# A change to a kernel

A Trainium2 kernel in Tile. Each change is traced through the code before it is run; then its result is given, and at the end why.

## The inputs

From the reference program:

~~~python
kernel_name = 'mk_flamingo_gated_d1_seqx_r4_b375f2'
~~~

The reference program's inputs, by name, type and shape:

~~~text
x: float32 [4, 512, 512]
ctx_1024: float32 [4, 512, 256]
g_xattn: float32 [1]
g_ffn: float32 [1]
L0_xattn_in_proj_w: float32 [512, 256]
L0_xattn_conv_w: float32 [512, 4]
L0_xattn_conv_b: float32 [512]
L0_xattn_x_proj_w: float32 [48, 512]
L0_xattn_dt_proj_w: float32 [512, 16]
L0_xattn_dt_proj_b: float32 [512]
L0_xattn_A_log: float32 [512, 16]
L0_xattn_D: float32 [512]
L0_ffn_W1: float32 [7, 512, 512]
L0_ffn_Wg: float32 [7, 512, 512]
L0_ffn_W2: float32 [7, 512, 512]
L0_ffn_Ws1: float32 [512, 512]
L0_ffn_Wsg: float32 [512, 512]
L0_ffn_Ws2: float32 [512, 512]
L0_ffn_gate_w: float32 [512, 7]
L0_ffn_gate_b: float32 [7]
L0_ffn_biases: float32 [7]
~~~

## The kernel

This version passes the check below. Lines that stand in the diff are not repeated here, as marked.

~~~python
from contextlib import ExitStack
import concourse.bass as bass
import concourse.tile as tile
from concourse import mybir
from concourse.bass import ts
from concourse.masks import make_identity
from concourse._compat import with_exitstack
F32 = mybir.dt.float32
AF = mybir.ActivationFunctionType
ALU = mybir.AluOpType
AX = mybir.AxisListType
PSUM = bass.MemoryType.PSUM
DRAM = bass.MemoryType.DRAM
P = 128
NS = 16
DR = 16
DCONV = 4
NE = 7
TOPK = 3
EPS = 1e-5
NG = 2
I32 = mybir.dt.int32
CW, CB, DTB, DD, AL = 0, 4, 5, 6, 7
NPAR = 7 + NS
@with_exitstack
def gated_ssm_moe(
    ctx: ExitStack,
    tc: tile.TileContext,
    x: bass.AP,
    ctxT: bass.AP,
    g: bass.AP,
    in_wT: bass.AP,
    par: bass.AP,
    x_wT: bass.AP,
    dt_wT: bass.AP,
    w1: bass.AP,
    wg: bass.AP,
    w2: bass.AP,
    ws1: bass.AP,
    wsg: bass.AP,
    ws2: bass.AP,
    gate_w: bass.AP,
    gate_bb: bass.AP,
    out: bass.AP,
):
    nc = tc.nc
    B, L, D = x.shape
    NC = D // P
    NK = ctxT.shape[1] // P
    NX = DR + 2 * NS
    NFULL = L * TOPK // P + 1
    NSLOT = (L * TOPK + NE * (P - 1)) // P
    const = ctx.enter_context(tc.tile_pool(name="const", bufs=1))
    one = ctx.enter_context(tc.tile_pool(name="one", bufs=1))
    two = ctx.enter_context(tc.tile_pool(name="two", bufs=2))
    store = ctx.enter_context(tc.tile_pool(name="store", bufs=1, space=DRAM))
    wpool = ctx.enter_context(tc.tile_pool(name="weights", bufs=2))
    small = ctx.enter_context(tc.tile_pool(name="small", bufs=2))
    dram = ctx.enter_context(tc.tile_pool(name="dram", bufs=2, space=DRAM))
    ps_h = ctx.enter_context(tc.tile_pool(name="ps_h", bufs=1, space=PSUM))
    ps_o = ctx.enter_context(tc.tile_pool(name="ps_o", bufs=1, space=PSUM))
# ... lines 62 to 69 stand in the diff
    nc.sync.dma_start(x_w, x_wT.rearrange("(c p) k -> p c k", p=P))
    dt_w = const.tile([DR, D], F32, tag="dt_w", name="dt_w")
# ... lines 72 to 83 stand in the diff
        nc.gpsimd.memset(tie[:, e, 0:e], 1.0)
    before = const.tile([P, P], F32, tag="before", name="before")
    nc.gpsimd.memset(before, 1.0)
    nc.gpsimd.affine_select(
        before, before, pattern=[[1, P]], compare_op=ALU.is_gt, fill=0.0, base=0, channel_multiplier=-1
    )
    every = const.tile([P, P], F32, tag="every", name="every")
    nc.gpsimd.memset(every, 1.0)
    full_at = const.tile([P, NC], F32, tag="full_at", name="full_at")
    nc.gpsimd.iota(full_at, pattern=[[P, NC]], base=0, channel_multiplier=0,
                   allow_small_or_imprecise_dtypes=True)
    slot_no = const.tile([P, NSLOT], F32, tag="slot_no", name="slot_no")
    nc.gpsimd.iota(slot_no, pattern=[[1, NSLOT]], base=0, channel_multiplier=0,
                   allow_small_or_imprecise_dtypes=True)
# ... lines 98 to 271 stand in the diff
        bj = bp.unsqueeze(2).to_broadcast(full)
        be = bp.unsqueeze(3).to_broadcast(full)
        nc.vector.tensor_tensor(gt, bj, be, ALU.is_gt)
        nc.vector.tensor_tensor(eq, bj, be, ALU.is_equal)
        nc.vector.tensor_tensor(eq, eq, tie.unsqueeze(1).to_broadcast(full), ALU.mult)
# ... lines 277 to 296 stand in the diff
        nc.vector.tensor_tensor(
            filled,
            off[:, NC, :].unsqueeze(2).to_broadcast([P, NE, NC]),
            full_at.unsqueeze(1).to_broadcast([P, NE, NC]),
            ALU.is_gt,
        )
        tiles = tile_("tiles", [NE])
        nc.vector.tensor_reduce(tiles, filled, AX.X, ALU.add)
        upto = tile_("upto", [NE])
        nc.vector.tensor_tensor_scan(upto, every[:, 0:NE], tiles, 0.0, ALU.mult, ALU.add)
        nc.vector.tensor_tensor(tiles, upto, tiles, ALU.subtract)
        pos = tile_("pos", [NC, NE])
        nc.vector.tensor_tensor(pos, pc[:, 0], off[:, 0:NC, :], ALU.add)
# ... lines 310 to 333 stand in the diff
            slot_no.unsqueeze(2).to_broadcast([P, NSLOT, NE]),
            upto.unsqueeze(1).to_broadcast([P, NSLOT, NE]),
            ALU.is_ge,
        )
        expert = tile_("expert", [NSLOT])
        nc.vector.tensor_reduce(expert, past, AX.X, ALU.add)
# ... lines 340 to 473 stand in the diff
    import concourse.tile as _tile
    from concourse import mybir as _mybir
    from concourse.bass_utils import run_bass_kernel_spmd as _run
    a = {k: _np.asarray(v) for k, v in inputs.items()}
    pre = "L0_xattn_"
    nch = a[pre + "D"].shape[0]
    col = lambda v: v.reshape(nch, -1)
    par = _np.concatenate(
        [col(a[pre + k]) for k in ("conv_w", "conv_b", "dt_proj_b", "D", "A_log")], axis=1
    )
    par = par.reshape(nch // P, P, NPAR).transpose(1, 0, 2)
    f = "L0_ffn_"
    ins = [
        ("x", a["x"]),
        ("ctxT", a["ctx_1024"].transpose(0, 2, 1)),
        ("g", _np.stack([a["g_xattn"], a["g_ffn"]], axis=1)),
        ("in_wT", a[pre + "in_proj_w"].T),
        ("par", par),
        ("x_wT", a[pre + "x_proj_w"].T),
        ("dt_wT", a[pre + "dt_proj_w"].T),
        ("w1", a[f + "W1"]), ("wg", a[f + "Wg"]), ("w2", a[f + "W2"]),
        ("ws1", a[f + "Ws1"]), ("wsg", a[f + "Wsg"]), ("ws2", a[f + "Ws2"]),
        ("gate_w", a[f + "gate_w"]),
        ("gate_bb", _np.concatenate([a[f + "gate_b"], a[f + "biases"]])[None, :]),
    ]
    nc = _bacc.Bacc("TRN2", target_bir_lowering=False, num_devices=1)
    arrays, args = {}, []
    for name, v in ins:
        v = _np.ascontiguousarray(v)
        arrays[f"in_{name}_dram"] = v
        args.append(
            nc.dram_tensor(f"in_{name}_dram", v.shape, _mybir.dt.from_np(v.dtype), kind="ExternalInput").ap()
        )
    args.append(nc.dram_tensor("out_0_dram", a["x"].shape, _mybir.dt.float32, kind="ExternalOutput").ap())
    with _tile.TileContext(nc) as tc:
        gated_ssm_moe(tc, *args)
    r = _run(nc, [arrays], core_ids=[0])
    return r.results[0]["out_0_dram"]
~~~

## The check

Each version is built for the chip and then run in the instruction-level simulator with its race detector on. The run must end, and the outputs must be finite and agree with the reference within bounds. A version can fail by a data race, a semaphore race, a deadlock, NaN or inf, wrong values, a read of memory that it has not written, or a refusal by the build. The simulator fills memory that was never written with NaN and refuses most reads of bytes that still belong to an earlier tile. Tile gives a tile its slot at its first write; tiles of one tag take their slots in the order in which the code first writes them, while other ready work may be reordered; a deadlock over slots is found when the kernel is built.

## Change 1, to the kernel above

~~~diff
--- before.py
+++ after.py
@@ -62,8 +62,18 @@
     ps_t = ctx.enter_context(tc.tile_pool(name="ps_t", bufs=2, space=PSUM))
     ps_s = ctx.enter_context(tc.tile_pool(name="ps_s", bufs=1, space=PSUM))
     ps_a = ctx.enter_context(tc.tile_pool(name="ps_a", bufs=2, space=PSUM))
+    ctx.enter_context(tc.manual_schedule())
     in_w = const.tile([P, NK, D], F32, tag="in_w", name="in_w")
     nc.sync.dma_start(in_w, in_wT.rearrange("(k p) e -> p k e", p=P))
+    def load_ctx(b):
+        cT = one.tile([P, NK, L], F32, tag="cT", name=f"cT_{b}")
+        nc.sync.dma_start(cT, ctxT[b].rearrange("(k p) l -> p k l", p=P))
+        return cT
+    def load_x(b):
+        xx = two.tile([P, NC, D], F32, tag="xx", name=f"xx_{b}")
+        nc.sync.dma_start(xx, x[b].rearrange("(c p) d -> p c d", p=P))
+        return xx
+    ctxs, xxs = {0: load_ctx(0)}, {}
     pr = const.tile([P, NC, NPAR], F32, tag="pr", name="pr")
     nc.sync.dma_start(pr, par)
     x_w = const.tile([P, NC, NX], F32, tag="x_w", name="x_w")
@@ -72,12 +82,18 @@
     nc.sync.dma_start(dt_w, dt_wT)
     gs = const.tile([P, 2], F32, tag="gs", name="gs")
     nc.sync.dma_start(gs, g.to_broadcast([P, 2]))
+    xxs[0] = load_x(0)
     gw = const.tile([P, NC, NE], F32, tag="gw", name="gw")
-    gbb = const.tile([P, 2, NE], F32, tag="gbb", name="gbb")
+    nc.sync.dma_start(gw, gate_w.rearrange("(c p) e -> p c e", p=P))
+    gb = const.tile([NE, 1], F32, tag="gb", name="gb")
+    nc.sync.dma_start(gb, gate_bb[:, 0:NE].rearrange("o e -> e o"))
+    bias = const.tile([P, NE], F32, tag="bias", name="bias")
+    nc.sync.dma_start(bias, gate_bb[:, NE : 2 * NE].to_broadcast([P, NE]))
+    between = const.tile([P, 1], F32, tag="between", name="between")
+    mhalf = const.tile([P, NC], F32, tag="mhalf", name="mhalf")
+    nc.gpsimd.memset(mhalf, -0.5)
     ident = const.tile([P, P], F32, tag="ident", name="ident")
     make_identity(nc, ident)
-    mhalf = const.tile([P, NC], F32, tag="mhalf", name="mhalf")
-    nc.gpsimd.memset(mhalf, -0.5)
     tie = const.tile([P, NE, NE], F32, tag="tie", name="tie")
     nc.gpsimd.memset(tie, 0.0)
     for e in range(1, NE):
@@ -98,174 +114,193 @@
     choice = const.tile([P, TOPK], F32, tag="choice", name="choice")
     nc.gpsimd.iota(choice, pattern=[[1, TOPK]], base=0, channel_multiplier=0,
                    allow_small_or_imprecise_dtypes=True)
-    xs = store.tile([NSLOT * P, D], F32, tag="xs", name="xs")
+    xs = [store.tile([NSLOT * P, D], F32, tag=f"xs{k}", name=f"xs{k}") for k in range(2)]
     ys = store.tile([NSLOT * P, D], F32, tag="ys", name="ys")
     empty = two.tile([P, D], F32, tag="xn", bufs=NC, name="empty")
     nc.gpsimd.memset(empty, 0.0)
-    nc.scalar.dma_start(
-        xs.rearrange("(i p) d -> p i d", p=P), empty.unsqueeze(1).to_broadcast([P, NSLOT, D])
-    )
-    nc.scalar.dma_start(
-        ys[NFULL * P :, :].rearrange("(i p) d -> p i d", p=P),
-        empty.unsqueeze(1).to_broadcast([P, NSLOT - NFULL, D]),
-    )
+    def clear():
+        for dst, n in ((xs[0], 0), (ys, NFULL), (xs[1], 0)):
+            nc.sync.dma_start(
+                dst[n * P :, :].rearrange("(i p) d -> p i d", p=P),
+                empty.unsqueeze(1).to_broadcast([P, NSLOT - n, D]),
+            )
     tg = const.tile([P, 2], F32, tag="tg", name="tg")
     nc.scalar.activation(tg, gs, AF.Tanh)
     a_neg = const.tile([P, NC, NS], F32, tag="a_neg", name="a_neg")
     nc.scalar.activation(a_neg, pr[:, :, AL : AL + NS], AF.Exp)
     nc.vector.tensor_scalar(a_neg, a_neg, -1.0, None, ALU.mult)
-    def norm_stats(xx, what):
-        st = small.tile([P, NC, 6], F32, tag="st", name=f"st_{what}")
-        mv = small.tile([P, NC, 2], F32, tag=f"mv{what[0]}", name=f"mv_{what}")
-        for c in range(NC):
-            nc.vector.bn_stats(st[:, c, :], xx[:, c, :])
-            nc.vector.bn_aggr(mv[:, c, :], st[:, c, :])
+    def stats(st, mv, xx, c):
+        nc.vector.bn_stats(st[:, c, :], xx[:, c, :])
+        nc.vector.bn_aggr(mv[:, c, :], st[:, c, :])
+    def row_scale(mv, what):
         ve = small.tile([P, NC], F32, tag="ve", name=f"ve_{what}")
         nc.vector.tensor_scalar(ve, mv[:, :, 1], EPS, None, ALU.add)
         rstd = small.tile([P, NC], F32, tag=f"rstd{what[0]}", name=f"rstd_{what}")
         nc.gpsimd.tensor_tensor(rstd, ve, mhalf, ALU.pow)
-        return mv, rstd
-    def load(b):
-        cT = one.tile([P, NK, L], F32, tag="cT", name=f"cT_{b}")
-        nc.sync.dma_start(cT, ctxT[b].rearrange("(k p) l -> p k l", p=P))
-        xx = two.tile([P, NC, D], F32, tag="xx", name=f"xx_{b}")
-        nc.sync.dma_start(xx, x[b].rearrange("(c p) d -> p c d", p=P))
-        return cT, xx
-    def ssm(b, cT, xx, done):
-        mv, rstd = norm_stats(xx, f"z_{b}")
-        nmr = small.tile([P, NC], F32, tag="nmr", name=f"nmr_{b}")
+        nmr = small.tile([P, NC], F32, tag=f"nmr{what[0]}", name=f"nmr_{what}")
         nc.vector.scalar_tensor_tensor(nmr, mv[:, :, 0], -1.0, rstd, ALU.mult, ALU.mult)
+        return rstd, nmr
+    state = {}
+    def pre(b):
+        cT = ctxs.pop(b)
         u = one.tile([P, NC, L], F32, tag="u", name=f"u_{b}")
+        xcs = []
+        def silu(c):
+            nc.scalar.activation(u[:, c, :], xcs[c], AF.Silu)
         for c in range(NC):
-            pin = ps_s.tile([P, L], F32, tag="s", name=f"pin_{b}_{c}")
+            pin = spare(f"pin_{b}_{c}")
             for k in range(NK):
                 nc.tensor.matmul(pin, in_w[:, k, ts(c, P)], cT[:, k, :], start=(k == 0), stop=(k == NK - 1))
-            xp = two.tile([P, L + DCONV - 1], F32, tag="xp", name=f"xp_{b}_{c}")
-            nc.gpsimd.memset(xp[:, 0 : DCONV - 1], 0.0)
-            nc.scalar.copy(xp[:, DCONV - 1 :], pin)
             xc = two.tile([P, L], F32, tag="t", bufs=3, name=f"xc_{b}_{c}")
+            xcs.append(xc)
             last = CW + DCONV - 1
-            nc.vector.tensor_scalar(
-                xc, xp[:, DCONV - 1 :], pr[:, c, last : last + 1], pr[:, c, CB : CB + 1], ALU.mult, ALU.add
+            nc.scalar.activation(
+                xc, pin, AF.Identity, bias=pr[:, c, CB : CB + 1], scale=pr[:, c, last : last + 1]
             )
-            for k in range(DCONV - 1):
+            for k in range(1, DCONV):
                 nc.vector.scalar_tensor_tensor(
-                    xc, xp[:, k : k + L], pr[:, c, CW + k : CW + k + 1], xc, ALU.mult, ALU.add
+                    xc[:, k:], pin[:, 0 : L - k], pr[:, c, last - k : last - k + 1], xc[:, k:],
+                    ALU.mult, ALU.add,
                 )
-            nc.scalar.activation(u[:, c, :], xc, AF.Silu)
-            yield
-        pxd = ps_s.tile([P, L], F32, tag="s", name=f"pxd_{b}")
+            if c > 0:
+                silu(c - 1)
+            yield 2.3
+        silu(NC - 1)
+        pxd = spare(f"pxd_{b}")
         for c in range(NC):
             nc.tensor.matmul(pxd[:NX, :], x_w[:, c, :], u[:, c, :], start=(c == 0), stop=(c == NC - 1))
         xd = one.tile([NX, L], F32, tag="xd", name=f"xd_{b}")
         nc.scalar.copy(xd, pxd[:NX, :])
         rows = dram.tile([2, NS, L], F32, tag="rows", name=f"rows_{b}")
         nc.sync.dma_start(rows.rearrange("k n l -> (k n) l"), xd[DR:NX, :])
+        bcs = {0: load_bc(b, rows, 0), NG: load_bc(b, rows, NG)}
+        yield 2.0
         delta = one.tile([P, NC, L], F32, tag="delta", name=f"delta_{b}")
         y = one.tile([P, NC, L], F32, tag="y", name=f"y_{b}")
         z = [two.tile([P, NG, L], F32, tag="h", name=f"z_{b}_{i}") for i in range(NC // NG)]
         for c in range(NC):
-            pdt = ps_s.tile([P, L], F32, tag="s", name=f"pdt_{b}_{c}")
+            pdt = spare(f"pdt_{b}_{c}")
             nc.tensor.matmul(pdt, dt_w[:, ts(c, P)], xd[0:DR, :], start=True, stop=True)
-            nc.vector.tensor_scalar(delta[:, c, :], pdt, pr[:, c, DTB : DTB + 1], None, ALU.add)
-            zc = z[c // NG][:, c % NG, :]
-            nc.vector.scalar_tensor_tensor(zc, delta[:, c, :], -1.0, delta[:, c, :], ALU.mult, ALU.min)
-            nc.scalar.activation(zc, zc, AF.Exp)
-        yield
+            dtb = pr[:, c, DTB : DTB + 1]
+            nc.scalar.activation(z[c // NG][:, c % NG, :], pdt, AF.Abs, bias=dtb)
+            nc.scalar.activation(delta[:, c, :], pdt, AF.Relu, bias=dtb)
+            yield 1.0
+        for i in range(NC // NG):
+            nc.scalar.activation(z[i], z[i], AF.Exp, scale=-1.0)
+        yield 1.5
         for i in range(NC // NG):
             nc.scalar.activation(y[:, i * NG : (i + 1) * NG, :], z[i], AF.Ln, bias=1.0)
+        yield 1.0
         for c in range(NC):
             zc = z[c // NG][:, c % NG, :]
             wm = two.tile([P, L], F32, tag="t", bufs=3, name=f"wm_{b}_{c}")
-            nc.vector.tensor_scalar(wm, zc, 1.0, -1.0, ALU.add, ALU.add)
-            nc.vector.tensor_tensor(wm, zc, wm, ALU.subtract)
-            nc.vector.tensor_tensor(wm, wm, y[:, c, :], ALU.add)
-            nc.vector.scalar_tensor_tensor(delta[:, c, :], delta[:, c, :], 0.0, wm, ALU.max, ALU.add)
-            nc.vector.tensor_scalar(y[:, c, :], u[:, c, :], pr[:, c, DD : DD + 1], None, ALU.mult)
+            nc.vector.tensor_scalar(wm, zc, 1.0, None, ALU.add)
+            nc.vector.scalar_tensor_tensor(wm, wm, 1.0, zc, ALU.subtract, ALU.subtract)
+            nc.vector.tensor_tensor(wm, y[:, c, :], wm, ALU.subtract)
+            nc.vector.tensor_tensor(delta[:, c, :], delta[:, c, :], wm, ALU.add)
+            nc.scalar.activation(y[:, c, :], u[:, c, :], AF.Copy, scale=pr[:, c, DD : DD + 1])
             nc.vector.tensor_tensor(u[:, c, :], u[:, c, :], delta[:, c, :], ALU.mult)
-            yield
-        before_it = None
-        def in_turn(inst):
-            nonlocal before_it
-            if before_it is not None:
-                tc.add_manual_dep(
-                    inst.ins, before_it.ins.name,
-                    mybir.DependencyInfo(mybir.DependencyClass.NoSync, mybir.DependencyReason.DATA),
-                )
-            before_it = inst
+            yield 3.0
+        state[b] = u, delta, y, rows, bcs
+    def load_bc(b, rows, g0):
+        bc = two.tile([P, 2, NG, L], F32, tag="bc", name=f"bc_{b}_{g0}")
+        nc.sync.dma_start(bc, rows[:, g0 : g0 + NG, :].partition_broadcast(P))
+        return bc
+    def loop(b):
+        u, delta, y, rows, bcs = state[b]
+        szs, gates = [], []
         for g0 in range(0, NS, NG):
-            bc = two.tile([P, 2, NG, L], F32, tag="bc", name=f"bc_{b}_{g0}")
-            nc.sync.dma_start(bc, rows[:, g0 : g0 + NG, :].partition_broadcast(P))
+            bc = bcs.pop(g0)
             for c in range(NC):
                 who = f"{b}_{g0}_{c}"
                 h = two.tile([P, NG, L], F32, tag="h", name=f"h_{who}")
                 nc.gpsimd.tensor_tensor(
                     h, bc[:, 0], u[:, c, :].unsqueeze(1).to_broadcast([P, NG, L]), ALU.mult
                 )
+                if g0 + NG == NS and c > 0:
+                    gates.append((y[:, c - 1, :], szs[c - 1]))
+                    nc.gpsimd.tensor_tensor(y[:, c - 1, :], y[:, c - 1, :], szs[c - 1], ALU.mult)
                 for j in range(NG):
                     da = ps_a.tile([P, L], F32, tag="da", name=f"da_{who}_{j}")
                     nc.scalar.activation(
                         da, delta[:, c, :], AF.Exp, scale=a_neg[:, c, g0 + j : g0 + j + 1]
                     )
-                    in_turn(nc.vector.tensor_tensor_scan(h[:, j, :], da, h[:, j, :], 0.0, ALU.mult, ALU.add))
-                in_turn(nc.vector.tensor_tensor(h, h, bc[:, 1], ALU.mult))
+                    nc.vector.tensor_tensor_scan(h[:, j, :], da, h[:, j, :], 0.0, ALU.mult, ALU.add)
+                nc.vector.tensor_tensor(h, h, bc[:, 1], ALU.mult)
                 for j in range(NG):
-                    in_turn(nc.vector.tensor_tensor(y[:, c, :], y[:, c, :], h[:, j, :], ALU.add))
-                yield
-        for c in range(NC):
-            sz = two.tile([P, L], F32, tag="t", bufs=3, name=f"sz_{b}_{c}")
-            nc.scalar.activation(
-                sz, xx[:, c, :], AF.Silu, bias=nmr[:, c : c + 1], scale=rstd[:, c : c + 1]
-            )
-            nc.gpsimd.tensor_tensor(y[:, c, :], y[:, c, :], sz, ALU.mult)
-        yield
+                    nc.vector.tensor_tensor(y[:, c, :], y[:, c, :], h[:, j, :], ALU.add)
+                yield 5.0
+                if g0 == 8 and c == 0 and b + 1 < B:
+                    ctxs[b + 1] = load_ctx(b + 1)
+                if g0 == 10:
+                    if c == 0:
+                        st = small.tile([P, NC, 6], F32, tag="st", name=f"st_z_{b}")
+                        mv = small.tile([P, NC, 2], F32, tag="mvz", name=f"mv_z_{b}")
+                    stats(st, mv, xxs[b], c)
+                    if c == NC - 1:
+                        rstd, nmr = row_scale(mv, f"z_{b}")
+                if g0 == 12 and c == NC - 1:
+                    for k in range(NC):
+                        sz = two.tile([P, L], F32, tag="xn", bufs=NC, name=f"sz_{b}_{k}")
+                        szs.append(sz)
+                        nc.scalar.activation(
+                            sz, xxs[b][:, k, :], AF.Silu, bias=nmr[:, k : k + 1], scale=rstd[:, k : k + 1]
+                        )
+            if g0 + 2 * NG < NS:
+                bcs[g0 + 2 * NG] = load_bc(b, rows, g0 + 2 * NG)
+        nc.gpsimd.tensor_tensor(y[:, NC - 1, :], y[:, NC - 1, :], szs[NC - 1], ALU.mult)
+        state[b] = y
+    def post(b):
+        y, xx = state.pop(b), xxs[b]
+        st = small.tile([P, NC, 6], F32, tag="st", name=f"st_f_{b}")
+        mv = small.tile([P, NC, 2], F32, tag="mvf", name=f"mv_f_{b}")
         for t in range(NC):
-            pt = ps_s.tile([P, D], F32, tag="s", name=f"pt_{b}_{t}")
+            pt = spare(f"pt_{b}_{t}")
             for c in range(NC):
                 nc.tensor.transpose(pt[:, ts(c, P)], y[:, c, ts(t, P)], ident)
             nc.vector.scalar_tensor_tensor(xx[:, t, :], pt, tg[:, 0:1], xx[:, t, :], ALU.mult, ALU.add)
-        yield
-        mv2, rstd2 = norm_stats(xx, f"f_{b}")
+            stats(st, mv, xx, t)
+            yield 2.0
+        rstd, nmr = row_scale(mv, f"f_{b}")
         xnT = one.tile([P, NC, L], F32, tag="xnT", name=f"xnT_{b}")
         xns = []
         for t in range(NC):
             xn = two.tile([P, D], F32, tag="xn", bufs=NC, name=f"xn_{b}_{t}")
             xns.append(xn)
-            nc.vector.tensor_scalar(
-                xn, xx[:, t, :], mv2[:, t, 0:1], rstd2[:, t : t + 1], ALU.subtract, ALU.mult
+            nc.scalar.activation(
+                xn, xx[:, t, :], AF.Identity, bias=nmr[:, t : t + 1], scale=rstd[:, t : t + 1]
             )
-            pn = ps_s.tile([P, NC, P], F32, tag="s", name=f"pn_{b}_{t}")
+            pn = spare(f"pn_{b}_{t}").rearrange("p (c q) -> p c q", c=NC)
             for c in range(NC):
                 nc.tensor.transpose(pn[:, c, :], xn[:, ts(c, P)], ident)
             nc.scalar.copy(xnT[:, :, ts(t, P)], pn)
-            yield
-        done.append((xx, xnT, xns))
-    STEPS = 3 * NC + 1 + NC * NS // NG + 2
-    def route(b, xnT):
-        pg = ps_s.tile([P, NC, NE], F32, tag="s", name=f"pg_{b}")
+            yield 2.0
+        pl = spare(f"pl_{b}")
+        for c in range(NC):
+            nc.tensor.matmul(pl[:NE, :], gw[:, c, :], xnT[:, c, :], start=(c == 0), stop=(c == NC - 1))
+        lg = two.tile([P, L], F32, tag="t", bufs=3, name=f"lg_{b}")
+        nc.scalar.activation(lg[:NE, :], pl[:NE, :], AF.Identity, bias=gb)
+        yield 4.0
+        pg = spare(f"pg_{b}")[:, 0 : NC * NE].rearrange("p (t e) -> p t e", t=NC)
         for t in range(NC):
-            for c in range(NC):
-                nc.tensor.matmul(
-                    pg[:, t, :], xnT[:, c, ts(t, P)], gw[:, c, :], start=(c == 0), stop=(c == NC - 1)
-                )
+            nc.tensor.transpose(pg[:, t, :], lg[:NE, ts(t, P)], ident[:NE, :NE])
         def tile_(name, shape):
             return small.tile([P, *shape], F32, tag=name, name=f"{name}_{b}")
         def over_t(ap):
             return ap.unsqueeze(1).to_broadcast([P, NC, NE])
         def over_e(ap):
             return ap.unsqueeze(2).to_broadcast([P, NC, NE])
+        s = tile_("s", [NC])
+        nc.vector.tensor_reduce(s, pg, AX.X, ALU.max)
         pb = tile_("pb", [NC, NE])
-        nc.vector.tensor_tensor(pb, pg, over_t(gbb[:, 0, :]), ALU.add)
-        s = tile_("s", [NC])
-        nc.vector.tensor_reduce(s, pb, AX.X, ALU.max)
-        nc.vector.tensor_tensor(pb, pb, over_e(s), ALU.subtract)
+        nc.vector.tensor_tensor(pb, pg, over_e(s), ALU.subtract)
         nc.scalar.activation(pb, pb, AF.Exp)
         s2 = tile_("s2", [NC])
         nc.vector.tensor_reduce(s2, pb, AX.X, ALU.add)
         nc.vector.reciprocal(s2, s2)
         nc.vector.tensor_tensor(pb, pb, over_e(s2), ALU.mult)
         bp = tile_("bp", [NC, NE])
-        nc.vector.tensor_tensor(bp, pb, over_t(gbb[:, 1, :]), ALU.add)
+        nc.vector.tensor_tensor(bp, pb, over_t(bias), ALU.add)
         gt = tile_("gt", [NC, NE, NE])
         eq = tile_("eq", [NC, NE, NE])
         full = [P, NC, NE, NE]
@@ -277,20 +312,34 @@
         nc.vector.tensor_tensor(gt, gt, eq, ALU.add)
         rank = tile_("rank", [NC, NE])
         nc.vector.tensor_reduce(rank, gt, AX.X, ALU.add)
+        sel = tile_("sel", [NC, NE])
+        nc.vector.tensor_scalar(sel, rank, TOPK - 0.5, None, ALU.is_lt)
+        pc = spare(f"pc_{b}")[:, 0 : 2 * NC * NE].rearrange("p (k t e) -> p k t e", k=2, t=NC)
+        nc.tensor.matmul(pc[:, 0], before, sel, start=True, stop=True)
+        nc.tensor.matmul(pc[:, 1], every, sel, start=True, stop=True)
         we = tile_("we", [NC, NE])
-        nc.vector.scalar_tensor_tensor(we, rank, TOPK - 0.5, pb, ALU.is_lt, ALU.mult)
+        nc.vector.tensor_tensor(we, sel, pb, ALU.mult)
         s3 = tile_("s3", [NC])
         nc.vector.tensor_reduce(s3, we, AX.X, ALU.add)
         nc.vector.reciprocal(s3, s3)
         nc.vector.tensor_scalar(s3, s3, tg[:, 1:2], None, ALU.mult)
         nc.vector.tensor_tensor(we, we, over_e(s3), ALU.mult)
-        sel = tile_("sel", [NC, NE])
-        nc.vector.tensor_scalar(sel, rank, TOPK - 0.5, None, ALU.is_lt)
-        pc = ps_s.tile([P, 2, NC, NE], F32, tag="s", name=f"pc_{b}")
-        nc.tensor.matmul(pc[:, 0], before, sel, start=True, stop=True)
-        nc.tensor.matmul(pc[:, 1], every, sel, start=True, stop=True)
+        chosen = [P, NC, TOPK, NE]
+        eqk = tile_("eqk", [NC, TOPK, NE])
+        for t in range(NC):
+            nc.vector.tensor_tensor(
+                eqk[:, t],
+                rank[:, t, :].unsqueeze(1).to_broadcast([P, TOPK, NE]),
+                choice.unsqueeze(2).to_broadcast([P, TOPK, NE]),
+                ALU.is_equal,
+            )
+        pk = tile_("pk", [NC, TOPK, NE])
+        nc.vector.tensor_tensor(pk, eqk, we.unsqueeze(2).to_broadcast(chosen), ALU.mult)
+        wk = tile_("wk", [NC, TOPK])
+        nc.vector.tensor_reduce(wk, pk, AX.X, ALU.add)
         off = tile_("off", [NC + 1, NE])
         nc.vector.memset(off[:, 0, :], 0.0)
+        yield 7.0
         for t in range(NC):
             nc.vector.tensor_tensor(off[:, t + 1, :], off[:, t, :], pc[:, 1, t, :], ALU.add)
         filled = tile_("filled", [NE, NC])
@@ -310,24 +359,20 @@
         nc.vector.scalar_tensor_tensor(
             pos, tiles.unsqueeze(1).to_broadcast([P, NC, NE]), float(P), pos, ALU.mult, ALU.add
         )
-        chosen = [P, NC, TOPK, NE]
-        eqk = tile_("eqk", [NC, TOPK, NE])
-        for t in range(NC):
-            nc.vector.tensor_tensor(
-                eqk[:, t],
-                rank[:, t, :].unsqueeze(1).to_broadcast([P, TOPK, NE]),
-                choice.unsqueeze(2).to_broadcast([P, TOPK, NE]),
-                ALU.is_equal,
-            )
         pk = tile_("pk", [NC, TOPK, NE])
         nc.vector.tensor_tensor(pk, eqk, pos.unsqueeze(2).to_broadcast(chosen), ALU.mult)
         posk = tile_("posk", [NC, TOPK])
         nc.vector.tensor_reduce(posk, pk, AX.X, ALU.add)
         place = small.tile([P, NC, TOPK], I32, tag="place", name=f"place_{b}")
         nc.vector.tensor_copy(place, posk)
-        nc.vector.tensor_tensor(pk, eqk, we.unsqueeze(2).to_broadcast(chosen), ALU.mult)
-        wk = tile_("wk", [NC, TOPK])
-        nc.vector.tensor_reduce(wk, pk, AX.X, ALU.add)
+        for t in range(NC):
+            for k in range(TOPK):
+                put = nc.gpsimd.indirect_dma_start(
+                    xs[b % 2], bass.IndirectOffsetOnAxis(ap=place[:, t, k : k + 1], axis=0), xns[t], None
+                )
+                tc.declare_no_dep(put.ins, group=f"put_{b}", reason="places are all different")
+                tc.add_to_no_dep_group(f"put_{b}", put.ins)
+                nc.gpsimd.memset(between, 0.0)
         past = tile_("past", [NSLOT, NE])
         nc.vector.tensor_tensor(
             past,
@@ -340,134 +385,265 @@
         table = small.tile([P, NSLOT + 1], I32, tag="table", name=f"table_{b}")
         nc.vector.tensor_scalar(table[:, 0:NSLOT], expert, NE - 1.0, None, ALU.min)
         nc.vector.tensor_copy(table[:, NSLOT : NSLOT + 1], upto[:, NE - 1 : NE])
-        return place, wk, table
-    def gather_tokens(b, xns, place):
-        for t in range(NC):
-            for k in range(TOPK):
-                nc.gpsimd.indirect_dma_start(
-                    xs, bass.IndirectOffsetOnAxis(ap=place[:, t, k : k + 1], axis=0), xns[t], None
-                )
-    def load_expert(what, s1, sg, s2):
-        got = []
-        for tag, src in (("w1", s1), ("wg", sg), ("w2", s2)):
-            t = wpool.tile([P, NC, D], F32, tag=tag, name=f"{tag}_{what}")
-            nc.sync.dma_start(t, src)
-            got.append(t)
-        return got
-    def shared(b, xnT, xx, tick):
-        t1, tgw, t2 = load_expert(f"s{b}", *(w.rearrange("(c p) h -> p c h", p=P) for w in (ws1, wsg, ws2)))
-        hT = one.tile([P, NC, L], F32, tag="hTs", name=f"hTs_{b}")
-        for hc in range(NC):
-            p1 = ps_h.tile([P, L], F32, tag="p1", name=f"p1s_{b}_{hc}")
-            for c in range(NC):
-                nc.tensor.matmul(p1, t1[:, c, ts(hc, P)], xnT[:, c, :], start=(c == 0), stop=(c == NC - 1))
-            p2 = ps_h.tile([P, L], F32, tag="p2", name=f"p2s_{b}_{hc}")
-            for c in range(NC):
-                nc.tensor.matmul(p2, tgw[:, c, ts(hc, P)], xnT[:, c, :], start=(c == 0), stop=(c == NC - 1))
-            sg = two.tile([P, L], F32, tag="sg", name=f"sgs_{b}_{hc}")
-            nc.scalar.activation(sg, p1, AF.Silu)
-            nc.vector.tensor_tensor(hT[:, hc, :], sg, p2, ALU.mult)
-            tick()
-        for t in range(NC):
-            po = ps_o.tile([P, D], F32, tag="po", name=f"pos_{b}_{t}")
-            for hc in range(NC):
-                nc.tensor.matmul(po, hT[:, hc, ts(t, P)], t2[:, hc, :], start=(hc == 0), stop=(hc == NC - 1))
-            nc.vector.scalar_tensor_tensor(xx[:, t, :], po, tg[:, 1:2], xx[:, t, :], ALU.mult, ALU.add)
-    def turned(src, what):
-        pt = ps_t.tile([P, NC, P], F32, tag="pt", name=f"pt_{what}")
-        for c in range(NC):
-            nc.tensor.transpose(pt[:, c, :], src[:, ts(c, P)], ident)
-        t = two.tile([P, NC, P], F32, tag="turned", bufs=4, name=f"turned_{what}")
-        nc.scalar.copy(t, pt)
-        return t
-    def tile_in(b, i, table):
-        what = f"{b}_{i}"
+        yield 4.0
+        ready[b] = xnT, place, wk, table
+    ready = {}
+    front = True
+    n_spare = 0
+    def spare(name):
+        nonlocal n_spare
+        n_spare += 1
+        if front:
+            pool, tag = ((ps_s, "s"), (ps_h, "p1"), (ps_t, "pt"), (ps_h, "p2"), (ps_t, "pt"), (ps_o, "po"))[n_spare % 6]
+            return pool.tile([P, L], F32, tag=tag, name=name)
+        return ps_s.tile([P, L], F32, tag="s", name=name)
+    class Weights:
+        def __init__(self, what, src):
+            self.what, self.src, self.t = what, src, {}
+        def load(self, k, into=None):
+            t = into or wpool.tile([P, NC, D], F32, tag=f"w{k}", name=f"w{k}_{self.what}")
+            nc.sync.dma_start(t, self.src(k))
+            self.t[k] = t
+    def shared_weights(b):
+        return Weights(f"s{b}", lambda k: (ws1, wsg, ws2)[k].rearrange("(c p) h -> p c h", p=P))
+    def tile_weights(b, i, table):
         e = nc.values_load(
             table[0:1, i : i + 1], engines=[mybir.EngineType.SP], min_val=0, max_val=NE - 1,
             skip_runtime_bounds_check_because="a count of comparisons, cut off at NE - 1",
         )
-        xt = two.tile([P, D], F32, tag="xt", name=f"xt_{what}")
-        nc.sync.dma_start(xt, xs[ts(i, P), :])
-        t1, tgw, t2 = load_expert(
-            what, *(w[bass.ds(e, 1)].rearrange("o (c p) h -> p (o c) h", p=P) for w in (w1, wg, w2))
+        return Weights(
+            f"{b}_{i}", lambda k: (w1, wg, w2)[k][bass.ds(e, 1)].rearrange("o (c p) h -> p (o c) h", p=P)
         )
-        xT = turned(xt, f"x_{what}")
-        p1 = ps_h.tile([P, D], F32, tag="p1", name=f"p1_{what}")
+    def turn(src, what):
+        pt = ps_t.tile([P, NC, P], F32, tag="pt", name=f"pt_{what}")
         for c in range(NC):
-            nc.tensor.matmul(p1, xT[:, c, :], t1[:, c, :], start=(c == 0), stop=(c == NC - 1))
-        p2 = ps_h.tile([P, D], F32, tag="p2", name=f"p2_{what}")
+            nc.tensor.transpose(pt[:, c, :], src[:, ts(c, P)], ident)
+        return pt
+    def turned(pt, what):
+        t = two.tile([P, NC, P], F32, tag="turned", bufs=3, name=f"turned_{what}")
+        nc.scalar.copy(t, pt)
+        return t
+    def mm(pool, tag, name, lhs, rhs):
+        p = pool.tile([P, D], F32, tag=tag, name=name)
         for c in range(NC):
-            nc.tensor.matmul(p2, xT[:, c, :], tgw[:, c, :], start=(c == 0), stop=(c == NC - 1))
-        h = two.tile([P, D], F32, tag="sg", name=f"sg_{what}")
-        nc.scalar.activation(h, p1, AF.Silu)
-        nc.vector.tensor_tensor(h, h, p2, ALU.mult)
-        return b, i, h, t2
-    def tile_out(b, i, h, t2):
-        what = f"{b}_{i}"
-        hT = turned(h, f"h_{what}")
-        po = ps_o.tile([P, D], F32, tag="po", name=f"po_{what}")
-        for c in range(NC):
-            nc.tensor.matmul(po, hT[:, c, :], t2[:, c, :], start=(c == 0), stop=(c == NC - 1))
-        yo = two.tile([P, D], F32, tag="yo", name=f"yo_{what}")
-        nc.scalar.copy(yo, po)
-        nc.sync.dma_start(ys[ts(i, P), :], yo)
-    def rest(b, i, table, n):
+            nc.tensor.matmul(p, lhs(c), rhs(c), start=(c == 0), stop=(c == NC - 1))
+        return p
+    def rows_in(b, i):
+        xt = two.tile([P, D], F32, tag="xt", name=f"xt_{b}_{i}")
+        nc.sync.dma_start(xt, xs[b % 2][ts(i, P), :])
+        return xt
+    def rest(b, i, table, n, into):
         with tc.If(n > i):
-            tile_out(*tile_in(b, i, table))
+            what = f"{b}_{i}"
+            w = tile_weights(b, i, table)
+            for k in range(3):
+                w.load(k, into[k])
+            xT = turned(turn(rows_in(b, i), f"x_{what}"), f"x_{what}")
+            p1 = mm(ps_h, "p1", f"p1_{what}", lambda c: xT[:, c, :], lambda c: w.t[0][:, c, :])
+            p2 = mm(ps_h, "p2", f"p2_{what}", lambda c: xT[:, c, :], lambda c: w.t[1][:, c, :])
+            h = two.tile([P, D], F32, tag="sg", name=f"h_{what}")
+            nc.scalar.activation(h, p1, AF.Silu)
+            nc.vector.tensor_tensor(h, h, p2, ALU.mult)
+            hT = turned(turn(h, f"h_{what}"), f"h_{what}")
+            po = mm(ps_o, "po", f"po_{what}", lambda c: hT[:, c, :], lambda c: w.t[2][:, c, :])
+            yo = two.tile([P, D], F32, tag="yo", name=f"yo_{what}")
+            nc.scalar.copy(yo, po)
+            nc.sync.dma_start(ys[ts(i, P), :], yo)
             if i + 1 < NSLOT:
-                rest(b, i + 1, table, n)
+                rest(b, i + 1, table, n, into)
     def combine(b, xx, place, wk):
+        def add(t, k, got):
+            nc.vector.scalar_tensor_tensor(
+                xx[:, t, :], got, wk[:, t, k : k + 1], xx[:, t, :], ALU.mult, ALU.add
+            )
+            if k == TOPK - 1:
+                nc.sync.dma_start(out[b, ts(t, P), :], xx[:, t, :])
+        behind = []
         for t in range(NC):
             for k in range(TOPK):
                 got = two.tile([P, D], F32, tag="got", bufs=3, name=f"got_{b}_{t}_{k}")
                 nc.gpsimd.indirect_dma_start(
                     got, None, ys, bass.IndirectOffsetOnAxis(ap=place[:, t, k : k + 1], axis=0)
                 )
-                nc.vector.scalar_tensor_tensor(
-                    xx[:, t, :], got, wk[:, t, k : k + 1], xx[:, t, :], ALU.mult, ALU.add
-                )
-            nc.sync.dma_start(out[b, ts(t, P), :], xx[:, t, :])
-    TICKS = NC + NFULL - 1
-    cT, xx = load(0)
-    nc.sync.dma_start(gw, gate_w.rearrange("(c p) e -> p c e", p=P))
-    nc.sync.dma_start(gbb.rearrange("p k e -> p (k e)"), gate_bb.to_broadcast([P, 2 * NE]))
-    done = []
-    for _ in ssm(0, cT, xx, done):
-        pass
-    left = None
-    for b in range(B):
-        xx, xnT, xns = done.pop()
-        place, wk, table = route(b, xnT)
-        gather_tokens(b, xns, place)
-        if left is not None:
-            combine(*left)
-        following, ticks, taken = iter(()), 0, 0
-        if b + 1 < B:
-            following = ssm(b + 1, *load(b + 1), done)
-        def tick():
-            nonlocal ticks, taken
-            ticks += 1
-            while taken * TICKS < ticks * STEPS:
-                taken += 1
-                next(following, None)
-        shared(b, xnT, xx, tick)
-        pending = None
-        for i in range(NFULL):
-            got = tile_in(b, i, table)
-            if pending is not None:
-                tile_out(*pending)
-            pending = got
-            tick()
-        tile_out(*pending)
-        for _ in following:
-            pass
+                behind.append((t, k, got))
+                if len(behind) == 3:
+                    add(*behind.pop(0))
+                    yield
+        for a in behind:
+            add(*a)
+        if b + 2 < B:
+            xxs[b + 2] = load_x(b + 2)
+        yield
+    SLOT = 3.5
+    def experts(b, left):
+        xnT, place, wk, table = ready.pop(b)
+        xx = xxs[b]
+        ws = held.pop(b)
         n = nc.values_load(
             table[0:1, NSLOT : NSLOT + 1], min_val=0, max_val=NSLOT,
             skip_runtime_bounds_check_because="no more tiles than NSLOT can be in use",
         )
-        rest(b, NFULL, table, n)
-        left = b, xx, place, wk
-    combine(*left)
+        W = {-1: ws, 0: tile_weights(b, 0, table)}
+        for k in range(3):
+            W[0].load(k)
+        hTs = one.tile([P, NC, L], F32, tag="hTs", name=f"hTs_{b}")
+        xt, xT, hs, hT = {}, {}, {}, {}
+        prev = left if left is not None else iter(())
+        def others():
+            return 0.75 if next(prev, 0) is None else 0.0
+        def sgs(hc, p1):
+            sg = two.tile([P, L], F32, tag="sg", name=f"sgs_{b}_{hc}")
+            nc.scalar.activation(sg, p1, AF.Silu)
+            return sg
+        p2, sg = None, None
+        for hc in range(NC):
+            p1 = mm(ps_h, "p1", f"p1s_{b}_{hc}", lambda c: ws.t[0][:, c, ts(hc, P)], lambda c: xnT[:, c, :])
+            if p2 is not None:
+                nc.vector.tensor_tensor(hTs[:, hc - 1, :], sg, p2, ALU.mult)
+            yield SLOT, 0.7 + others()
+            sg = sgs(hc, p1)
+            p2 = mm(ps_h, "p2", f"p2s_{b}_{hc}", lambda c: ws.t[1][:, c, ts(hc, P)], lambda c: xnT[:, c, :])
+            yield SLOT, others()
+        W[1] = tile_weights(b, 1, table)
+        W[1].load(0)
+        W[1].load(1)
+        xt[0], xt[1] = rows_in(b, 0), rows_in(b, 1)
+        nc.vector.tensor_tensor(hTs[:, NC - 1, :], sg, p2, ALU.mult)
+        def second(t):
+            pos = mm(ps_o, "po", f"pos_{b}_{t}", lambda c: hTs[:, c, ts(t, P)], lambda c: ws.t[2][:, c, :])
+            if t == NC - 1:
+                W[1].load(2)
+            return pos
+        def sum_up(t, pos):
+            nc.vector.scalar_tensor_tensor(xx[:, t, :], pos, tg[:, 1:2], xx[:, t, :], ALU.mult, ALU.add)
+        pos = {}
+        pt = turn(xt[0], f"x_{b}_0")
+        ptx, pth, po = {}, {}, {}
+        xT[0] = turned(pt, f"x_{b}_0")
+        last_tile = NFULL - 1
+        for i in range(NFULL + 1):
+            real = i <= last_tile
+            if real:
+                what = f"{b}_{i}"
+                p1 = mm(ps_h, "p1", f"p1_{what}", lambda c: xT[i][:, c, :], lambda c: W[i].t[0][:, c, :])
+            if i - 2 in po:
+                yo = two.tile([P, D], F32, tag="yo", name=f"yo_{b}_{i - 2}")
+                nc.scalar.copy(yo, po.pop(i - 2))
+                nc.sync.dma_start(ys[ts(i - 2, P), :], yo)
+            if real and 2 <= i + 1 <= last_tile:
+                W[i + 1].load(2)
+            if i in (0, 1):
+                yield SLOT, others()
+                if i == 1:
+                    sum_up(1, pos[1])
+                pos[2 * i] = second(2 * i)
+            if real:
+                yield SLOT, others()
+            if real:
+                h = two.tile([P, D], F32, tag="sg", name=f"h_{what}")
+                nc.scalar.activation(h, p1, AF.Silu)
+                hs[i] = h
+                if i + 2 <= last_tile:
+                    W[i + 2] = tile_weights(b, i + 2, table)
+                    W[i + 2].load(0)
+            if i - 1 in hs:
+                pth[i - 1] = turn(hs.pop(i - 1), f"h_{b}_{i - 1}")
+            if i in (0, 1):
+                sum_up(2 * i, pos[2 * i])
+            if real:
+                p2 = mm(ps_h, "p2", f"p2_{what}", lambda c: xT[i][:, c, :], lambda c: W[i].t[1][:, c, :])
+                yield SLOT + 0.6, 0.2 + others()
+            if i - 1 in pth:
+                hT[i - 1] = turned(pth.pop(i - 1), f"h_{b}_{i - 1}")
+            if real:
+                nc.vector.tensor_tensor(hs[i], hs[i], p2, ALU.mult)
+                if i + 2 <= last_tile:
+                    W[i + 2].load(1)
+            if i + 1 <= last_tile:
+                pt = turn(xt.pop(i + 1), f"x_{b}_{i + 1}")
+                xT[i + 1] = turned(pt, f"x_{b}_{i + 1}")
+                if i + 2 <= last_tile:
+                    xt[i + 2] = rows_in(b, i + 2)
+            if i == 0:
+                pos[1] = second(1)
+            if i == 1:
+                pos[3] = second(3)
+                yield SLOT, others()
+                sum_up(3, pos[3])
+            if i - 1 in hT:
+                po[i - 1] = mm(
+                    ps_o, "po", f"po_{b}_{i - 1}", lambda c: hT[i - 1][:, c, :], lambda c: W[i - 1].t[2][:, c, :]
+                )
+            yield SLOT + 0.6, 0.7 + others()
+            if i == last_tile:
+                into = [
+                    wpool.tile([P, NC, D], F32, tag=f"w{k}", name=f"w{k}_r{b}") for k in range(3)
+                ]
+            if i == last_tile and b + 1 < B:
+                held[b + 1] = shared_weights(b + 1)
+                for k in range(2):
+                    held[b + 1].load(k)
+        i = last_tile
+        yo = two.tile([P, D], F32, tag="yo", name=f"yo_{b}_{i}")
+        nc.scalar.copy(yo, po.pop(i))
+        nc.sync.dma_start(ys[ts(i, P), :], yo)
+        if b + 1 < B:
+            held[b + 1].load(2)
+        for _ in prev:
+            pass
+        rest(b, NFULL, table, n, into)
+        lefts[b] = combine(b, xx, place, wk)
+    held, lefts = {}, {}
+    def ssm_line():
+        nonlocal clear
+        yield from pre(0)
+        clear()
+        held[0] = shared_weights(0)
+        for k in range(3):
+            held[0].load(k)
+        xxs[1] = load_x(1)
+        for b in range(B):
+            yield from loop(b)
+            a, z = post(b), pre(b + 1) if b + 1 < B else iter(())
+            while True:
+                d = next(a, None)
+                if d is None:
+                    break
+                yield d
+                d = next(z, None)
+                if d is not None:
+                    yield d
+            yield None
+            for d in z:
+                yield d
+    line = ssm_line()
+    tV = tP = 0.0
+    def advance_ssm():
+        nonlocal tV
+        d = next(line, 0)
+        if d:
+            tV += d
+        return d
+    while advance_ssm() is not None:
+        pass
+    left = None
+    for b in range(B):
+        front = False
+        tP = max(tP, tV)
+        for pe, dve in experts(b, left):
+            tP += pe
+            tV += dve
+            while tV < tP:
+                d = advance_ssm()
+                if d is None:
+                    break
+                if d == 0:
+                    break
+        while b + 1 < B and b + 1 not in ready:
+            advance_ssm()
+        left = lefts.pop(b)
+    for _ in left:
+        pass
 def kernel(**inputs):
     import numpy as _np
     import concourse.bacc as _bacc
~~~

### Trace

**1. Inventory.**
- `tc.manual_schedule()` is entered. `load_ctx`, `load_x` and early loads are added.
- `gbb` is replaced by `gb` [7,1] and `bias` [P,7]. `between` is new and `mhalf` moves.
- `xs` becomes two DRAM tiles, and clearing moves into `clear()` on sync.
- `norm_stats` splits into `stats` and `row_scale`.
- `ssm` splits into `pre`, `loop` and `post`. Conv reads PSUM directly, softplus is rewritten, and the gate `sz` moves to tag `xn`.
- Routing uses `pl`, `lg`, `pg`. The puts get a no-dependence group.
- `spare` rotates over `s`, `p1`, `pt`, `p2`, `po`.
- Expert work is software-pipelined in `experts`. `rest` takes `into`, and `combine` becomes a generator.
- A pacing loop with `tV`, `tP` interleaves the two lines.

The shapes are taken as L = D = 512, so NC = 4, NFULL = 13, NSLOT = 18.

**2. Is the new convolution the same sum?** Old: `xp[:, k : k + L]` with weight `CW + k`, a delay of 3-k. New: delay k with weight `last - k` on `xc[:, k:]`. The same pairs result, and the first k columns get nothing, as zero padding gave. Each DVE instruction has one PSUM input, `pin`, which the Trainium skill's PSUM page permits.

**3. Softplus.** z = exp(-|d|), y = ln(1+z), and `wm` becomes ((z+1)-1)-z, then y minus that. The old code had z-((z+1)-1)+y. These are equal. `delta` holds Relu(d) in place of max(d,0). Equal again.

**4. Router.** `pl[:NE]` is [7,512] from K=128 chunks, and the bias `gb` is per partition. Four transposes of [7,128] against `ident[:NE,:NE]` fill `pg` [128,4,7]. None accumulates, so sharing a bank costs no data. `pb` subtracts the row max of the biased logits. Same softmax. `eqk` and `wk` move earlier, but `rank` and `we` precede them.

**5. PSUM space and rotation.** Banks: p1, p2, po, pt×2, s, da×2 = 8. With `front` False, `spare` has one bank. `pc` is read after `yield 7.0`; can `pre` ask for `s` in between? That is post's 10th yield. Pre's steps are 4 conv, 1 xd, 4 dt, Exp (10th), Ln, 4 wm. The 10th allocates no PSUM. Every other `spare` tile has its readers issued before a yield.

**6. SBUF tags in fixed order.**
- `t` (3): `lg` stays live over post's 9th yield. Pre's 9th step is dt c=3, which takes no `t` tile.
- `xn` (4): `empty`, then 4 `sz`. The fourth needs `empty` free, and its readers in `clear()` are issued before `loop(0)`.
- `y`: y_{b+1} is first written at pre step 11; y_b is last read at post step 4.
- `turned` (3): at i=2 the live ones are x2 and h0 or h1, since x1 ended with p2 of i=1 and h0 with po[0].
- `sg` (2): h_i needs h_{i-2}, transposed in trip i-1.
- Space: `xp` (about 4 KiB) and one `turned` slot (2 KiB) go; additions are small.

**7. Does `gates` order hold?** At g0=14, c=1, y[:,0] is multiplied by `szs[0]` after c=0 finished its adds. The four `sz` come at g0=12, c=3. y[:,3] is multiplied after the loop.

**8. Generator pacing: can `xxs[2]` be read before it exists?** Experts adds about 195 to tP and about 15 directly to tV, leaving about 180 for the line. The line for b=1 needs 12 + 160 + 31 + 17.7, about 221. It therefore does not run past its `yield None` early; the `while` then completes `ready[1]`. In experts(1), combine(0) needs 11 calls of `others()`: 8 in the shared part, then the third of i=0. `load_x(2)` is thus issued well before loop(2) reaches g0=10.

**9. `ys` reuse.** The first store of experts(b+1) into `ys` is at i=2. By the end of i=0 there were 12 `others()` calls, so all 12 gathers of batch b are already issued ahead of it. `got` has 3 slots, and each add precedes the gather that reuses its slot. `xs` slots past the chosen places hold zeros or earlier finite rows.

**10. Weight slots: a deadlock?** Tags w0 and w1: `W[i + 2].load(0)` follows p1 of trip i, `load(1)` follows p2. Closed. Tag w2 differs: `W[i+1].load(2)` is issued at the head of trip i, while its slot frees with po[i-1] at the end of trip i. At i=1, W[2] even precedes W[1]: W[2] needs pos_3, and W[1], issued in `second(3)`, needs po[0].

So SP waits on PE work written later. Does that PE work need anything behind it on SP? p1 and p2 of trip i use weights loaded in trip i-2 or earlier; `xt[i+1]` was requested in trip i-1. Neither needs it. pos_3 also needs `sum_up(2)` on DVE, behind line steps. Their `bc` comes from SP, issued two groups ahead: four steps of 5 lie between a load and its use. The window is 3.5 + 3.5 + 4.1 = 11.1, about three steps. No cycle. For i=2..11 the window is 7.6, shorter still. This relies on the manual order being per engine, not one global order; the printed lines do not say.

**11. Wrap of w0..w2 at the batch end.** Order: tile 12, shared b+1, `into` (first written in the If), then W[0] of b+1. The shared weights stay live, and the slot of `into` comes free after `rest`. With slots taken from those free, W[0] gets it.

**12. po tag, one bank.** pos_0, sum 0, pos_1, sum 1, pos_2, sum 2, pos_3, sum 3, po[0]; then each copy to `yo` at trip i precedes po[i-1]. po[12] is copied after the loop.

**13. Puts.** `declare_no_dep` covers only group `put_{b}`, whose rows are distinct by `rank` and `pos`. The clears and `rows_in` are outside that group, so their edges remain. `xs[b % 2]` separates neighbouring batches.

**14. Operands.** `AF.Copy` with a pointer scale, and Identity with pointer bias and scale, fit what the skill states for ACTIVATE. GpSimd touches no PSUM in the new lines.

**15. Weighing.** No arithmetic change alters a value apart from rounding, and each slot hand-over traced resolves. The riskiest access is the early `W[i + 1].load(2)`, closed because po[i-1] and pos_3 need no DMA queued behind it. If it fails, a slot deadlock at build is likeliest. A pass is forecast.

Verdict before the run: it passes the check (chance of passing: 68 in 100).

### Result

The version passed the check. It also gave the right result on a Trainium2 chip.

## Why change 1 passed

A near version deadlocked:

~~~text
DeadlockException: Deadlock detected!
Tile w0_0_13_2067 (needed by I-2063, BassTileConditionalBlock from kernel.py::434) is waiting for a slot of tag 'w0' of pool 'weights' (bufs=2); only 1 of that tag's slots is held (by w0_s1_2022), but this control-flow block can't start until as many are free as its body uses.
If the tiles on a line above must be live at the same time, raise bufs= for their tag or give some of them another tag.
  line 683, in kernel: with _tile.TileContext(nc) as tc:
~~~

From that version to this one (the hunks that bear on the fault; 7 others are left out):

~~~diff
--- before.py
+++ after.py
@@ -399,6 +401,6 @@
         def __init__(self, what, src):
             self.what, self.src, self.t = what, src, {}
-        def load(self, k):
-            t = wpool.tile([P, NC, D], F32, tag=f"w{k}", name=f"w{k}_{self.what}")
+        def load(self, k, into=None):
+            t = into or wpool.tile([P, NC, D], F32, tag=f"w{k}", name=f"w{k}_{self.what}")
             nc.sync.dma_start(t, self.src(k))
             self.t[k] = t
@@ -431,10 +433,10 @@
         nc.sync.dma_start(xt, xs[b % 2][ts(i, P), :])
         return xt
-    def rest(b, i, table, n):
+    def rest(b, i, table, n, into):
         with tc.If(n > i):
             what = f"{b}_{i}"
             w = tile_weights(b, i, table)
             for k in range(3):
-                w.load(k)
+                w.load(k, into[k])
             xT = turned(turn(rows_in(b, i), f"x_{what}"), f"x_{what}")
             p1 = mm(ps_h, "p1", f"p1_{what}", lambda c: xT[:, c, :], lambda c: w.t[0][:, c, :])
@@ -449,7 +451,6 @@
             nc.sync.dma_start(ys[ts(i, P), :], yo)
             if i + 1 < NSLOT:
-                rest(b, i + 1, table, n)
+                rest(b, i + 1, table, n, into)
     def combine(b, xx, place, wk):
-        behind = None
         def add(t, k, got):
             nc.vector.scalar_tensor_tensor(
@@ -575,4 +576,8 @@
                 )
             yield SLOT + 0.6, 0.7 + others()
+            if i == last_tile:
+                into = [
+                    wpool.tile([P, NC, D], F32, tag=f"w{k}", name=f"w{k}_r{b}") for k in range(3)
+                ]
             if i == last_tile and b + 1 < B:
                 held[b + 1] = shared_weights(b + 1)
@@ -587,7 +592,5 @@
         for _ in prev:
             pass
-        rest(b, NFULL, table, n)
-        if b + 2 < B:
-            xxs[b + 2] = load_x(b + 2)
+        rest(b, NFULL, table, n, into)
         lefts[b] = combine(b, xx, place, wk)
     held, lefts = {}, {}
~~~

The weakest place is the slot demand of the `If` block in `rest`. At `i == last_tile` the change loads the next batch's `w0` and `w1` through `held[b + 1].load(k)`. These stay live until `experts(b + 1)`, which is written after `rest`.

In the near version, `rest` called `w.load(k)`, so each of the nested bodies, tiles 13 to 17, made its own `w0` tile. The message gives the deciding rule: the block "can't start until as many are free as its body uses". With `bufs=2` and one slot held by `w0_s1_2022`, whose readers come after the block, `w0_0_13_2067` waits for ever. One slot was free and the block still could not start, so its body counts as needing both, although the message does not print the count.

Here `into` is made once outside, with one tile per tag. `w.load(k, into[k])` and `rest(b, i + 1, table, n, into)` pass it through every level, so the block needs one slot beside the held one.

The kernel before the change also made its tiles inside the nested blocks. It was protected because `shared` loaded the next batch's weights only after `rest`, so nothing later held a slot. The other differing hunks were not run separately.

The trace in hindsight. The forecast was right. Step 11 decided it: its order, "tile 12, shared b+1, `into`", is correct, but it omits that the block starts only when its whole body's slots are free and that `into` cuts the demand to one. Step 15 names a different riskiest place, the early `load(2)`.

Step 6 is false in "the live ones are x2 and h0 or h1": h0 was read by po[0] at the end of trip 1, and trip 2 adds h1 and x3. Three slots still suffice.

The sums of step 8 recount: 194.7, 15.2 before `others()`, 220.7. The 512 sizes were assumed; tile 13 in the message fits NFULL. Step 10 guessed a per-engine order and step 13 the scope of the group; the pass shows no deadlock or race there.

To carry over. When a change preloads tiles across a nested Tile `If`, count the slots of each tag that the whole nested body needs, and compare them with those left beside tiles whose last readers come after the block. One tile made outside and passed through the levels needs one slot.
